# Deeper pipelining of the expert tile loop: a third xsT and hT slot, a third hidden PSUM bank, and two transpose slots in xs_bank

A Trainium2 kernel in raw Bass, reviewed for correctness before it was run.

## The reference

~~~python
import numpy as np
import jax
import jax.numpy as jnp
def _softmax(x, axis=-1):
    return jax.nn.softmax(x, axis=axis)
def _gelu(x):
    return jax.nn.gelu(x, approximate=True)
def _silu(x):
    return jax.nn.silu(x)
def _sigmoid(x):
    return jax.nn.sigmoid(x)
def _layernorm(x, axis=-1, eps=1e-05):
    m = jnp.mean(x, axis=axis, keepdims=True)
    v = jnp.var(x, axis=axis, keepdims=True)
    return (x - m) / jnp.sqrt(v + eps)
def _scatter_add(tgt, idx, src, axis=0):
    return tgt.at[idx].add(src)
def _segment_sum(src, seg, n):
    return jax.ops.segment_sum(src, seg, n)
kernel_name = 'mk_seq_postln_d1_jaxref_r8_e687d2'
def setup_inputs(seed: int=0):
    np.random.seed(seed)
    _w = jnp.asarray
    def _L0_attn_setup():
        import jax, jax.numpy as jnp
        import numpy as np
        DIM = 128
        HEADS = 16
        HEAD_DIM = DIM // HEADS
        FEAT = 32
        B, N = (4, 512)
        def _elu1(x):
            return jnp.where(x > 0, x + 1.0, jnp.exp(x))
        key = jax.random.key(seed)
        k_x, k_qkv, k_proj, k_wo, k_bo = jax.random.split(key, 5)
        x = jax.random.normal(k_x, (B, N, DIM), dtype=jnp.float32)
        w_qkv = jax.random.normal(k_qkv, (DIM, 3 * DIM), dtype=jnp.float32) * (1.0 / np.sqrt(DIM))
        proj_matrix = jax.random.normal(k_proj, (HEADS, HEAD_DIM, FEAT), dtype=jnp.float32) * (1.0 / np.sqrt(HEAD_DIM))
        w_out = jax.random.normal(k_wo, (DIM, DIM), dtype=jnp.float32) * (1.0 / np.sqrt(DIM))
        b_out = jax.random.normal(k_bo, (DIM,), dtype=jnp.float32) * 0.01
        return {'x': x, 'w_qkv': w_qkv, 'proj_matrix': proj_matrix, 'w_out': w_out, 'b_out': b_out}
    _L0_attn_in = _L0_attn_setup()
    def _L0_ffn_setup():
        import jax, jax.numpy as jnp
        import numpy as np
        B, S, H, F, E = (4, 256, 128, 512, 8)
        key = jax.random.key(seed)
        ks = jax.random.split(key, 8)
        s = 1.0 / np.sqrt(H)
        sf = 1.0 / np.sqrt(F)
        return {'x': jax.random.normal(ks[0], (B, S, H), jnp.float32), 'wr': jax.random.uniform(ks[1], (H, E), jnp.float32, -s, s), 'br': jax.random.uniform(ks[2], (E,), jnp.float32, -s, s), 'w1': jax.random.uniform(ks[3], (E, H, F), jnp.float32, -s, s), 'b1': jax.random.uniform(ks[4], (E, F), jnp.float32, -s, s), 'w2': jax.random.uniform(ks[5], (E, F, H), jnp.float32, -sf, sf), 'b2': jax.random.uniform(ks[6], (E, H), jnp.float32, -sf, sf)}
    _L0_ffn_in = _L0_ffn_setup()
    _d = {'L0_attn_x': _L0_attn_in['x'], 'L0_attn_w_qkv': _L0_attn_in['w_qkv'], 'L0_attn_proj_matrix': _L0_attn_in['proj_matrix'], 'L0_attn_w_out': _L0_attn_in['w_out'], 'L0_attn_b_out': _L0_attn_in['b_out'], 'L0_ffn_wr': _L0_ffn_in['wr'], 'L0_ffn_br': _L0_ffn_in['br'], 'L0_ffn_w1': _L0_ffn_in['w1'], 'L0_ffn_b1': _L0_ffn_in['b1'], 'L0_ffn_w2': _L0_ffn_in['w2'], 'L0_ffn_b2': _L0_ffn_in['b2']}
    _x0 = _d['L0_attn_x']
    _d['L0_attn_x'] = jax.random.normal(jax.random.fold_in(jax.random.key(seed), 1), (4, 1024, 128), dtype=_x0.dtype)
    del _x0
    return _d
def reference(L0_attn_x, L0_attn_w_qkv, L0_attn_proj_matrix, L0_attn_w_out, L0_attn_b_out, L0_ffn_wr, L0_ffn_br, L0_ffn_w1, L0_ffn_b1, L0_ffn_w2, L0_ffn_b2):
    def _L0_attn_ref(x, w_qkv, proj_matrix, w_out, b_out):
        import jax, jax.numpy as jnp
        import numpy as np
        DIM = 128
        HEADS = 16
        HEAD_DIM = DIM // HEADS
        FEAT = 32
        B, N = (4, 512)
        def _elu1(x):
            return jnp.where(x > 0, x + 1.0, jnp.exp(x))
        b, n, d = x.shape
        h, hd = (HEADS, HEAD_DIM)
        qkv = x @ w_qkv
        q, k, v = jnp.split(qkv, 3, axis=-1)
        to_heads = lambda t: t.reshape(b, n, h, hd).transpose(0, 2, 1, 3)
        q, k, v = (to_heads(q), to_heads(k), to_heads(v))
        q_proj = _elu1(jnp.einsum('bhnd,hdf->bhnf', q, proj_matrix))
        k_proj = _elu1(jnp.einsum('bhnd,hdf->bhnf', k, proj_matrix))
        kv = jnp.einsum('bhnf,bhnd->bhfd', k_proj, v)
        attn = jnp.einsum('bhnf,bhfd->bhnd', q_proj, kv)
        k_sum = k_proj.sum(axis=2)
        z = 1.0 / (jnp.einsum('bhnf,bhf->bhn', q_proj, k_sum) + 1e-08)
        attn = attn * z[..., None]
        out = attn.transpose(0, 2, 1, 3).reshape(b, n, d)
        return out @ w_out + b_out
    def _L0_ffn_ref(x, wr, br, w1, b1, w2, b2):
        import jax, jax.numpy as jnp
        import numpy as np
        B, S, H, F, E = (4, 256, 128, 512, 8)
        scores = jnp.einsum('bsh,he->bse', x, wr) + br
        expert_id = jnp.argmax(scores, axis=-1)
        h = jnp.einsum('bsh,ehf->ebsf', x, w1) + b1[:, None, None, :]
        h = jax.nn.gelu(h, approximate=False)
        y = jnp.einsum('ebsf,efh->ebsh', h, w2) + b2[:, None, None, :]
        one_hot = jax.nn.one_hot(expert_id, E, dtype=x.dtype)
        out = jnp.einsum('ebsh,bse->bsh', y, one_hot)
        return out
    x = L0_attn_x
    x = _layernorm(x + _L0_attn_ref(x, L0_attn_w_qkv, L0_attn_proj_matrix, L0_attn_w_out, L0_attn_b_out), axis=-1)
    x = _layernorm(x + _L0_ffn_ref(x, L0_ffn_wr, L0_ffn_br, L0_ffn_w1, L0_ffn_b1, L0_ffn_w2, L0_ffn_b2), axis=-1)
    return x
_drawn_inputs = setup_inputs
def setup_inputs(seed=0):
    import zlib
    import numpy as np
    out = dict(_drawn_inputs(seed))
    spreads = {}
    factors = {'L0_ffn_b1': 3.144}
    for name, (base, spread) in spreads.items():
        noise = np.random.default_rng([zlib.crc32(name.encode()), seed]).standard_normal(out[name].shape)
        drawn = base * np.exp(spread * noise) if base else spread * noise
        out[name] = jnp.asarray(drawn.astype(out[name].dtype))
    for name, factor in factors.items():
        out[name] = (out[name] * factor).astype(out[name].dtype)
    return out
~~~

## The kernel before

This version passed the check below.

Parts that the change does not touch are left out, as marked.

~~~python
from contextlib import ExitStack
import concourse.bass as bass
from concourse import mybir
F32 = mybir.dt.float32
F32R = mybir.dt.float32r
BF16 = mybir.dt.bfloat16
I32 = mybir.dt.int32
ALU = mybir.AluOpType
ACT = mybir.ActivationFunctionType
AX = mybir.AxisListType
ENG = mybir.EngineType
P = 128
LN_EPS = 1e-5
DEN_EPS = 1e-8
def build(nc, x, w_qkv, proj, w_out, b_out, wr, br, w1, b1, w2, b2, out):
    B, N, D = x.shape
    H, HD, F = proj.shape
    E, _, FF = w1.shape
    T = B * N // P
    TB = N // P
    GT = 4
    G = T // GT
    NF = H * F
    C = NF // P
    HC = H // C
    CD = HC * HD
    FC = FF // P
    NT = T + E - 1
    CAP = B * N + P
    RW = D + 4
    NO_TOKEN = 1 << 20
# ... lines 32 to 35 left out
    sorted_rows = nc.dram_tensor("sorted_rows", [E * CAP, RW], F32, kind="Internal").ap()
    ctx = ExitStack()
    with ctx:
        def sb(name, shape, dt=F32):
            return ctx.enter_context(nc.sbuf_tensor(name, shape, dt))
        def sem(name):
            return ctx.enter_context(nc.semaphore(name))
        pair = [ctx.enter_context(nc.psum_tensor(f"pair{i}", [P, 1024], F32)) for i in range(3)]
        bank = [pair[i // 2][:, (i % 2) * 512:(i % 2 + 1) * 512] for i in range(6)]
        bank += [ctx.enter_context(nc.psum_tensor(f"bank{i}", [P, 512], F32)) for i in range(6, 8)]
        ident = sb("ident", [P, P])
        before = sb("before", [P, P], BF16)
        ones_bf = sb("ones_bf", [P, P], BF16)
# ... lines 49 to 70 left out
        WB = 6
        w1_slot = sb("w1_slot", [P, WB, FF])
        WX = FF + D + FC
        w2_sb = sb("w2_sb", [P, E * WX])
        w2_parts = w2_sb[:, :].rearrange("p (e x) -> p e x", e=E)
        b1_rows = sb("b1_rows", [E * FC, P])
        minus_half = sb("minus_half", [P, 6])
        apart = sb("apart", [P, 408])
# ... lines 79 to 82 left out
        KB = 4
        kfeat = sb("kfeat", [P, KB, NF])
        VB = 2 * GT
# ... lines 86 to 90 left out
        QB = 4
        XR = 4
        qexp = sb("qexp", [P, QB, 512])
        qfeat = sb("qfeat", [P, 2, C, 512])
        den_inv = sb("den_inv", [P, 2, 512])
        newton = sb("newton", [P, 512])
# ... lines 97 to 113 left out
        row_of = sb("row_of", [P, GT, E])
        row_pick = sb("row_pick", [P, GT, E])
        dest = sb("dest", [P, XR, GT], I32)
        used_i = sb("used_i", [1, E], I32)
        tiles_i = sb("tiles_i", [1, E], I32)
        tiles_f = sb("tiles_f", [1, E])
        ones_e = sb("ones_e", [1, E])
        first_tiles = sb("first_tiles", [1, E])
        left = sb("left", [1, E])
        kept = sb("kept", [1, E - 1])
        base = sb("base", [1, 1])
        tiles_end = sb("tiles_end", [1, E + 1])
        second_end = sb("second_end", [1, E + 1])
        second_tiles = sb("second_tiles", [1, E])
        both_tiles = sb("both_tiles", [1, E])
        jump = sb("jump", [1, E - 1])
        tile_no = sb("tile_no", [1, NT])
        past = sb("past", [1, NT, E - 1])
        past_jump = sb("past_jump", [1, NT, E - 1])
        t_expert = sb("t_expert", [1, NT])
        t_jump = sb("t_jump", [1, NT])
        t_row = sb("t_row", [1, NT])
        row_tab = sb("row_tab", [1, NT], I32)
        w_tab = sb("w_tab", [1, NT], I32)
        e_tab = sb("e_tab", [1, NT], I32)
        PR = 8
        PC = 3
        NPF = E * CAP // (P * PR * PC)
        assert NPF * P * PR * PC == E * CAP
        pad_rows = sb("pad_rows", [P, PR, RW])
        XS = 13
        xs = sb("xs", [P, XS, RW])
        xs_more = x_all[:, :, :].rearrange("p t d -> p (t d)")[:, 0:(NT - XS) * RW].rearrange("p (t w) -> p t w", w=RW)
        xsT = sb("xsT", [P, 2, P])
        stats3 = sb("stats3", [P, 6])
        mv3 = sb("mv3", [P, NT, 2])
        ve3 = sb("ve3", [P, NT])
        rstd3 = sb("rstd3", [P, NT])
        ln_eps = sb("ln_eps", [P, 1])
        log3 = sb("log3", [P, 3])
        inv3 = sb("inv3", [P, 3])
        var_inv = sb("var_inv", [P, 3])
        half_less = sb("half_less", [P, 3])
        bits_half = sb("bits_half", [P, 4], I32)
        guess = sb("guess", [P, 2, 4])
        var_guess = sb("var_guess", [P, 4])
        less_half = sb("less_half", [P, 4])
        w_in = sem("w_in")
        proj_in = sem("proj_in")
        wr_in = sem("wr_in")
        wout_in = sem("wout_in")
        const_in = sem("const_in")
        w1_loaded = [sem(f"w1_loaded{i}") for i in range(WB)]
        b1_in = sem("b1_in")
        b1_turned = sem("b1_turned")
        b1_ready = sem("b1_ready")
        ffn_in = sem("ffn_in")
        zeroed = sem("zeroed")
        ones_ready = sem("ones_ready")
        ident_ready = sem("ident_ready")
        mask_ready = sem("mask_ready")
        pool_consts = sem("pool_consts")
        pads_ready = sem("pads_ready")
        w_turned = sem("w_turned")
        w_turn_kept = sem("w_turn_kept")
        proj_ready = sem("proj_ready")
        w_feat_pre = sem("w_feat_pre")
# ... lines 181 to 234 left out
        rank_pre = sem("rank_pre")
        row_ready = sem("row_ready")
        pick_ready = sem("pick_ready")
        next_ready = sem("next_ready")
        dest_ready = sem("dest_ready")
        scattered = [sem(f"scattered{i}") for i in range(XR)]
        tab_step = sem("tab_step")
        prefilled = sem("prefilled")
        xs_loaded = [sem(f"xs_loaded{i}") for i in range(XS)]
        xs_turned = sem("xs_turned")
        xsT_ready = sem("xsT_ready")
        hid_pre = sem("hid_pre")
        hT_ready = sem("hT_ready")
        y_pre = sem("y_pre")
        yx_ready = sem("yx_ready")
        xb3_ready = sem("xb3_ready")
# ... lines 251 to 260 left out
        stored = sem("stored")
        TAB_E, TAB_A, TAB_B, TAB_C = 8, 14, 33, 49
        def reach(eng, s, count):
            if not isinstance(count, int) or count > 0:
                eng.wait_ge(s, count)
        def offset(eng, kind, table, t, most, first=TAB_A):
            if t == 0:
                eng.wait_ge(tab_step, first)
            if t == NA:
                eng.wait_ge(tab_step, TAB_B)
            if t == NB:
                eng.wait_ge(tab_step, TAB_C)
            return nc.values_load(table[0:1, t:t + 1], engines=(kind,), min_val=0, max_val=most,
                                  skip_runtime_bounds_check_because="made on the chip from counts that add up")
        def product(out, weights, moving, spans, start=True):
            for w, m in ((0, 0), (0, 1), (1, 0)):
                for to, of in spans:
                    last = nc.tensor.matmul(out[:, to], weights[:, w, :], moving[:, m, of], start=(start and w + m == 0), stop=(w == 1))
            return last
        HALF = NF // 2
        UT, UB = T // 2, TB // 2
        def pair_sums(u):
            return u - (u + 1) // UB if u > 0 else 0
        def summed(u):
            return u % UB < UB - 1
        kv_spans = [(slice(0, HALF), slice(0, HALF)), (slice(512, 512 + HALF + D + E), slice(HALF, NF + D + E))]
        keys = [pair[i][:, :].rearrange("p (a f) -> p a f", a=2)[:, :, 0:HALF] for i in range(3)]
        values = [pair[i][:, 512 + HALF:512 + HALF + D + E] for i in range(3)]
        kvT_part = [pair[i][:, HALF:512] for i in range(3)]
        kv_bank, xT_bank = bank[6], bank[7]
        def kvT_pair(b):
            return ((b + 1) * TB + 4) % 3 if b < B - 1 else 2
        kexp = qexp
        hT = qfeat[:, 0, 2:4, :]
        q_bank = [bank[7], bank[0], bank[1], bank[2]]
        num_bank, den_bank = bank[3], bank[6]
        o_tiles = pair[2][:, :].rearrange("p (a f) -> p a f", a=2)[:, :, 0:2 * (D + E)].rearrange("p a (i f) -> p a i f", i=2)
        def rank_slots(g):
            return bank[5 if g < G - 3 else 7][:, 384:384 + (GT + 1) * E]
        xs_bank, h_bank, y_bank = bank[0], [bank[1], bank[2]], [bank[3], bank[6], bank[4], bank[5]]
        GA, GB = 4, 6
        NA, NB = [-((E * (P - 1) - g * GT * P) // P) for g in (GA, GB)]
        assert NA < XS < NB < NT and (NT - XS) * RW <= T * D and (NB - XS) * RW <= 2 * GT * D
        BATCHES = [range(0, 6), range(29, 32), range(32, 34), range(34, 37)]
        ROOTS = [range(t, t + 4) for t in range(6, 26, 4)] + [range(26, 29)]
        ROOT_OF = {t: n for n, tiles in enumerate(ROOTS) for t in tiles}
        ROOT_STEPS = 12
        ROOT_FROM = {tiles[-1] + 1 + i: (n, 4 * i) for n, tiles in enumerate(ROOTS) for i in range(ROOT_STEPS // 4)}
        ALONE = BATCHES[-1][-1] + 1
        assert ALONE == NT - 2
        LAST_OF = {tiles[-1]: j for j, tiles in enumerate(BATCHES)}
        BATCH_OF = {t: j for j, tiles in enumerate(BATCHES) for t in tiles}
        LAST_ROWS = len(BATCHES[-1])
        MOST_ROWS = max(len(tiles) for tiles in BATCHES)
        NORMALISED_IN = {s: (s - 6,) for s in range(6, 28)}
        NORMALISED_IN |= {28: (22, 23), 29: (24,), 30: (25,), 31: (26,), 32: (27, 28), 33: (29, 30), 34: (31,), 35: (32, 33)}
        POWER_BEFORE = {27: 1, 30: 2, 34: 3}
        assert MOST_ROWS <= 6
        assert sorted(t for tiles in NORMALISED_IN.values() for t in tiles) == list(range(ALONE - LAST_ROWS))
        assert all(BATCHES[BATCH_OF[t]][-1] <= s if t in BATCH_OF else ROOTS[ROOT_OF[t]][-1] + 3 <= s
                   for s, tiles in NORMALISED_IN.items() for t in tiles)
        def row_slot(t):
            return xs[:, t, :] if t < XS else xs_more[:, t - XS, :]
        block = ctx.enter_context(nc.Block(no_gpsimd_drain=True))
        @block.sync
        def _(sp):
            def load_x(g):
                sp.dma_start(x_all[:, g * GT:(g + 1) * GT, :], x_groups[g]).then_inc(x_loaded[g], 16)
            sp.dma_start(wqkv_sb[:, :], w_qkv).then_inc(w_in, 16)
            sp.dma_start(proj_sb[:, :], proj.rearrange("h d f -> (h d) f")).then_inc(proj_in, 16)
            sp.dma_start(wr_sb[:, :], wr).then_inc(wr_in, 16)
            load_x(0)
            sp.dma_start(wout_sb[:, 0:D], w_out).then_inc(wout_in, 16)
# ... lines 334 to 345 left out
            for n in range(NPF):
                prefill(n)
            for c in range(FC):
                sp.dma_start(w2_parts[:, :, c * D:(c + 1) * D], w2[:, c * P:(c + 1) * P, :].rearrange("e p h -> p e h")
                             ).then_inc(ffn_in, 16)
            sp.dma_start(w2_parts[:, :, FF:FF + D], b2.unsqueeze(0).to_broadcast([P, E, D])).then_inc(ffn_in, 16)
            w1_pieces = w1.rearrange("e h (c d) -> (e h c) d", d=P)
            def load_rows(t):
                reach(sp, xs_turned, t - XS + 1)
                at = offset(sp, ENG.SP, row_tab, t, E * CAP - P)
                sp.dma_start(row_slot(t), sorted_rows[bass.ds(at, P), :]).then_inc(xs_loaded[t % XS], 16)
            def load_weights(t):
                reach(sp, hid_pre, t - WB + 1)
                at = offset(sp, ENG.SP, e_tab, t, (E - 1) * FF, TAB_E)
                sp.dma_start(w1_slot[:, t % WB, :], w1_pieces[bass.ds(at, FF), :].rearrange("(p c) d -> p (c d)", c=FC)
                             ).then_inc(w1_loaded[t % WB], 16)
            for t in range(4):
                load_weights(t)
            for i in range(XR):
                sp.wait_ge(scattered[i], 16 * GT * len(range(i, GA, XR)))
            for t in range(4):
                load_rows(t)
            for t in range(4, WB):
                load_weights(t)
            for t in range(4, NA):
                load_rows(t)
            for t in range(WB, NA + 2):
                load_weights(t)
            for i in range(XR):
# ... lines 375 to 391 left out
        def _(pool):
            g_ = nc.gpsimd
            g_.memset(ones_bf[:, :], 1.0)
            g_.memset(share[:, :], 1.0 / P).then_inc(ones_ready, 1)
            g_.memset(ident[:, :], 1.0).then_inc(zeroed, 1)
            g_.memset(head_mask[:, :], 1.0).then_inc(zeroed, 1)
            g_.memset(mean_of[:, :], 1.0 / D)
# ... lines 399 to 402 left out
            pool.wait_ge(zeroed, 2)
            g_.affine_select(out=ident[:, :], in_=ident[:, :], compare_op=ALU.is_equal, fill=0.0, base=0,
                             pattern=[[-1, P]], channel_multiplier=1).then_inc(ident_ready, 1)
            g_.affine_select(out=head_mask[:, :], in_=head_mask[:, :], compare_op=ALU.is_ge, fill=0.0, base=0,
# ... lines 407 to 490 left out
            def store(t):
                pool.wait_ge(y_ready, t + 1)
                g_.indirect_dma_start(out=out_rows, out_offset=bass.IndirectOffsetOnAxis(ap=row_slot(t)[:, D:D + 1].bitcast(I32), axis=0),
                                      in_=row_slot(t)[:, 0:D], in_offset=None, bounds_check=last_token,
                                      oob_is_err=False).then_inc(stored, 16)
# ... lines 496 to 526 left out
            for t in range(NT):
                if t in POWER_BEFORE:
                    inverse_deviations(POWER_BEFORE[t])
                store(t)
        @block.tensor
        def _(pe):
            mm = nc.tensor.matmul
            def keep_awake(n):
                for _ in range(n):
                    mm(bank[5][:, :], ones_bf[:, :], share[:, :].to_broadcast([P, 512]), start=True, stop=True)
            pe.wait_ge(ones_ready, 1)
            keep_awake(4)
            pe.wait_ge(ident_ready, 1)
            pe.wait_ge(w_in, 16)
            for i in range(2):
                nc.tensor.transpose(bank[0][:, i * P:(i + 1) * P], wqkv_sb[:, i * D:(i + 1) * D], ident[:, :]).then_inc(w_turned, 1)
            keep_awake(1)
            pe.wait_ge(w_turn_kept, 1)
            pe.wait_ge(proj_ready, 1)
            def feature_weights(i, out):
                mm(out, wT[:, i, :], proj_diag[:, :, :].rearrange("p h f -> p (h f)"), start=True, stop=True).then_inc(w_feat_pre, 1)
            feature_weights(1, bank[2][:, :])
            pe.wait_ge(wr_in, 16)
            mm(bank[3][:, 0:E], mean_of[:, :], wr_sb[:, :], start=True, stop=True).then_inc(wr_mean, 1)
            def turn_group(g):
                pe.wait_ge(x_loaded[g], 16)
                reach(pe, xT_low, g)
                for i in range(GT):
                    nc.tensor.transpose(xT_bank[:, i * P:(i + 1) * P], x_all[:, g * GT + i, :], ident[:, :]).then_inc(x_turned, 1)
            def keys_values(t):
                if t == 0:
# ... lines 558 to 569 left out
            def add_to(a, weights, feats, start, stop):
                for k in range(C):
                    heads = slice(k * CD, (k + 1) * CD)
                    last = mm(kv_bank[heads, a * P:(a + 1) * P], weights(heads), feats[:, k * P:(k + 1) * P],
                              start=start, stop=stop, skip_group_check=True)
                return last
            def add_kv(t):
                b = t // TB
# ... lines 578 to 588 left out
            def turn_kv(b):
                pe.wait_ge(kvT_kept, b + 1)
                pe.wait_ge(k_done, min((b + 1) * TB + 2, T))
                for a in range(2):
                    last = nc.tensor.transpose(kvT_part[kvT_pair(b)][:, a * P:(a + 1) * P], kvT[:, a * P:(a + 1) * P], ident[:, :])
                last.then_inc(kvT_turned, 1)
            def other_weights():
                feature_weights(0, bank[5][:, :])
                pe.wait_ge(wout_in, 16 * 2)
                nc.tensor.transpose(bank[4][:, 0:P], wout_sb[:, 0:D], ident[:, :]).then_inc(wout_turned, 1)
                pe.wait_ge(b1_in, 16)
                nc.tensor.transpose(bank[6][:, 0:E * FC], b1_rows[:, :], ident[0:E * FC, 0:E * FC]).then_inc(b1_turned, 1)
            def score_weights():
                pe.wait_ge(woutT_ready, 1)
                pe.wait_ge(wr_mid_ready, 1)
                mm(bank[4][:, P:P + E], woutT[:, :], wr_mid[:, :], start=True, stop=True)
                mm(bank[4][:, P + E:P + 2 * E], bout_col[:, :].to_broadcast([P, P]), wr_mid[:, :], start=True, stop=True).then_inc(wout_pre, 1)
            def q_chunk(g, k):
                n = g * C + k
                reach(pe, q_done, n - QB + 1)
                if n in (1, 2):
                    pe.wait_ge(k_done, T - 1)
                    pe.wait_ge(v_ready, T - 1)
                mm(q_bank[n % QB][:, :], ones_bf[:, :], share[:, :].to_broadcast([P, 512]), start=True, stop=False)
                product(q_bank[n % QB], wq_part[:, :, k * P:(k + 1) * P], xT_all[:, :, g * 512:(g + 1) * 512],
                        [(slice(0, 512), slice(0, 512))], start=False).then_inc(q_pre, 1)
# ... lines 615 to 638 left out
            def attend_half(g, a, out, done):
                b = g * GT // TB
                for k in range(C):
                    heads = slice(k * CD, (k + 1) * CD)
                    at = (b * 2 + a) * D + k * CD
                    last = mm(out[heads, :], kv_diag[:, at:at + CD], qfeat[:, g % 2, k, :], start=True, stop=True, skip_group_check=True)
                last.then_inc(done, 1)
            def denominators(g):
                pe.wait_ge(q_done, C * (g + 1))
# ... lines 648 to 653 left out
            def stay_awake(n, out):
                for _ in range(n):
                    mm(out, ones_bf[:, :], share[:, :].to_broadcast([P, 512]), start=True, stop=True)
            def project(g):
                pe.wait_ge(attnT_ready, g + 1)
                reach(pe, res_ready, g)
                reach(pe, mid_ready, g)
                for i in range(GT):
                    last = mm(o_tiles[:, i // 2, i % 2, :], attnT[:, g % 2, i * P:(i + 1) * P], wout_sb[:, :],
                              start=True, stop=True)
                last.then_inc(out_pre, 1)
            def ranks(g):
                pe.wait_ge(onehot_ready, g + 1)
                reach(pe, next_ready, g)
                reach(pe, row_ready, g)
                if g < G - 3:
                    pe.wait_ge(mid_ready, g + 2)
                mm(rank_slots(g), before[:, :], onehot[:, :, :].rearrange("p i e -> p (i e)"), start=True, stop=False)
                for i in range(GT):
                    last = mm(rank_slots(g)[:, (i + 1) * E:(GT + 1) * E], ones_bf[:, :],
                              onehot[:, i:i + 1, :].to_broadcast([P, GT - i, E]), start=False, stop=(i == GT - 1))
                last.then_inc(rank_pre, 1)
            def group_step(s):
                if 0 < s < G:
                    q_chunk(s, 0)
                    q_chunk(s, 1)
                    q_chunk(s, 2)
                if 0 <= s - 2 < G:
                    project(s - 2)
                if 0 <= s - 1 < G:
                    denominators(s - 1)
                    numerators(s - 1)
                if s < G:
                    q_chunk(s, 3)
                if 0 <= s - 3 < G:
                    ranks(s - 3)
            w_at = {}
            def weights_of(t):
                w_at[t] = offset(pe, ENG.PE, w_tab, t, (E - 1) * WX)
                if t == 0:
                    pe.wait_ge(ffn_in, 16 * (FC + 1))
            def turn(t):
                pe.wait_ge(xs_loaded[t % XS], 16 * (t // XS + 1))
                reach(pe, xsT_ready, t)
                nc.tensor.transpose(xs_bank[:, 0:P], row_slot(t)[:, 0:D], ident[:, :]).then_inc(xs_turned, 1)
            def up(t):
                pe.wait_ge(xsT_ready, t + 1)
                pe.wait_ge(w1_loaded[t % WB], 16 * (t // WB + 1))
                reach(pe, hT_ready, FC * (t - 1))
                for k in range(FC):
                    last = mm(h_bank[t % 2][:, k * P:(k + 1) * P], w1_slot[:, t % WB, k * P:(k + 1) * P], xsT[:, t % 2, :],
                              start=True, stop=True)
                last.then_inc(hid_pre, 1)
            def down(t):
                if t == 0:
                    pe.wait_ge(attnT_ready, G)
                if t == 2:
                    pe.wait_ge(res_ready, G)
                    pe.wait_ge(mid_ready, G)
                reach(pe, yx_ready, t - 3)
                for k in range(FC):
                    pe.wait_ge(hT_ready, FC * t + k + 1)
                    last = mm(y_bank[t % 4][:, 0:D], hT[:, t % 2, k * P:(k + 1) * P],
                              w2_sb[:, bass.ds(w_at[t] + k * D, D)], start=(k == 0), stop=(k == FC - 1))
                last.then_inc(y_pre, 1)
            def tile_step(s):
                if s + 2 < NT:
                    turn(s + 2)
                    weights_of(s + 2)
                if s + 1 < NT:
                    up(s + 1)
                down(s)
            for s in range(G):
                group_step(s)
            pe.wait_ge(q_done, C * (G - 1) + 2)
            stay_awake(3, bank[0])
            denominators(G - 1)
            stay_awake(3, bank[0])
            project(G - 2)
            numerators(G - 1)
            turn(0)
            weights_of(0)
            stay_awake(2, bank[2])
            turn(1)
            weights_of(1)
            up(0)
            up(1)
            turn(2)
            weights_of(2)
            project(G - 1)
            down(0)
            ranks(G - 3)
            up(2)
            turn(3)
            weights_of(3)
            down(1)
            up(3)
            turn(4)
            weights_of(4)
            down(2)
            ranks(G - 2)
            for s in range(3, 7):
                up(s + 1)
                turn(s + 2)
                weights_of(s + 2)
                down(s)
            ranks(G - 1)
# ... lines 761 to 763 left out
        def _(act):
            a_ = nc.scalar
            a_.preload_act_table_set("natural_log_exp_and_others")
            act.wait_ge(w_turned, 2)
            a_.copy(wT[:, :, :].rearrange("p a b -> p (a b)"), bank[0][:, 0:2 * P]).then_inc(w_turn_kept, 1)
            act.wait_ge(ident_ready, 1)
            a_.copy(wkv_part[:, 0, NF:NF + D], wqkv_sb[:, 2 * D:3 * D]).then_inc(w_high, 1)
            def high_weights(part, of):
                a_.copy(part[:, 0, 0:NF], of).then_inc(w_high, 1)
            act.wait_ge(w_feat_pre, 1)
            high_weights(wkv_part, bank[2][:, :])
            def keep_xT(g):
                act.wait_ge(x_turned, (g + 1) * GT)
                a_.copy(xT_all[:, 0, g * 512:(g + 1) * 512], xT_bank[:, :]).then_inc(xT_high, 1)
            def exp_keys(t):
                act.wait_ge(kv_pre, t + 1)
                reach(act, k_done, t - 2)
                e = kexp[:, t % 3, :].rearrange("p (a f) -> p a f", a=2)
                if t % 2:
                    a_.activation(e, keys[t % 3], ACT.Relu, bias=zero[:, :], scale=-1.0).then_inc(k_neg, 1)
                    act.wait_ge(k_neg, t // 2 + 1)
                    a_.activation(kexp[:, t % 3, :], kexp[:, t % 3, :], ACT.Exp, bias=zero[:, :], scale=-1.0).then_inc(k_exp, 1)
                else:
                    a_.activation(e, keys[t % 3], ACT.Exp).then_inc(k_exp, 1)
            def keep_values(t):
                if t >= VB:
                    act.wait_ge(kv_added, t - VB + 1)
                    act.wait_ge(xw_ready, (t - VB) // GT + 1)
                a_.copy(vals[:, t % VB, :], values[t % 3]).then_inc(v_ready, 1)
            def keep_kvT(b):
                act.wait_ge(kv_added, (b + 1) * TB)
                reach(act, kvT_turned, b)
                a_.copy(kvT[:, :], kv_bank[:, 0:2 * P]).then_inc(kvT_kept, 1)
            def exp_q(g, k):
                n = g * C + k
                act.wait_ge(q_pre, n + 1)
                reach(act, q_done, n - QB + 1)
                if n in (0, 2, 3):
                    act.wait_ge(k_done, (T - 2, 0, T - 1, T)[n])
                a_.activation(qexp[:, (n + 2) % QB, :], q_bank[n % QB][:, :], ACT.Exp, bias=minus_one[:, :]).then_inc(q_exp, 1)
            keep_xT(0)
            act.wait_ge(w_feat_pre, 2)
            high_weights(wq_part, bank[5][:, :])
            act.wait_ge(wout_turned, 1)
            a_.copy(woutT[:, :], bank[4][:, 0:P]).then_inc(woutT_ready, 1)
            for u in range(UT + 2):
                if u == UT + 1:
# ... lines 811 to 815 left out
                    for t in (2 * u, 2 * u + 1):
                        exp_keys(t)
                        keep_values(t)
                if u % 2 == 0 and u // 2 + 1 < G:
                    keep_xT(u // 2 + 1)
            def inverse(g):
                act.wait_ge(den_pre, g + 1)
                reach(act, rden_ready, g - 1)
                a_.activation(den_inv[:, g % 2, :], den_bank[:, :], ACT.Ln, bias=den_eps[:, :]).then_inc(log_ready, 1)
                act.wait_ge(log_ready, g + 1)
                a_.activation(den_inv[:, g % 2, :], den_inv[:, g % 2, :], ACT.Exp, bias=zero[:, :], scale=-1.0).then_inc(inv_ready, 1)
            def layer_norm(g, tiles=range(GT)):
                par = g % 2
                act.wait_ge(shift_ready, g + 1)
                act.wait_ge(number_ready, g + 1)
                for i in tiles:
                    a_.activation(x1[:, g % XR, i, 0:D], res[:, par, i, :], ACT.Identity,
                                  bias=shift[:, par, i:i + 1], scale=rstd[:, par, i:i + 1]).then_inc(x1_ready, 1)
            def group_step(s):
                if 0 < s < G:
                    exp_q(s, 0)
                    exp_q(s, 1)
                if s < G:
                    exp_q(s, 2)
                if 0 <= s - 3 < G:
                    layer_norm(s - 3)
                if 0 <= s - 1 < G:
                    inverse(s - 1)
                if s < G:
                    exp_q(s, 3)
            w_at = {}
            def keep_rows(t):
                act.wait_ge(xs_turned, t + 1)
                reach(act, hid_pre, t - 1)
                a_.copy(xsT[:, t % 2, :], xs_bank[:, 0:P]).then_inc(xsT_ready, 1)
                w_at[t] = offset(act, ENG.Activation, w_tab, t, (E - 1) * WX)
            def gelu(t):
                if t == 0:
                    act.wait_ge(b1_ready, 1)
                    act.wait_ge(attn_pre, G)
                reach(act, y_pre, t - 1)
                act.wait_ge(hid_pre, t + 1)
                for k in range(FC):
                    a_.activation(hT[:, t % 2, k * P:(k + 1) * P], h_bank[t % 2][:, k * P:(k + 1) * P], ACT.Gelu,
                                  bias=w2_sb[:, bass.ds(w_at[t] + (FF + D + k), 1)]).then_inc(hT_ready, 1)
            def tile_step(s):
                if s + 2 < NT:
                    keep_rows(s + 2)
                if s + 1 < NT:
                    gelu(s + 1)
            for s in range(G):
                group_step(s)
            inverse(G - 1)
            a_.preload_act_table_set("gelu_and_others")
            keep_rows(0)
            keep_rows(1)
            gelu(0)
            keep_rows(2)
            layer_norm(G - 3, (0, 1))
            gelu(1)
            keep_rows(3)
            layer_norm(G - 3, (2, 3))
            gelu(2)
            keep_rows(4)
            gelu(3)
            layer_norm(G - 2, (0,))
            for s in range(3, 10):
                tile_step(s)
                layer_norm(G - 2 + (s - 2) // GT, ((s - 2) % GT,))
            for s in range(10, NT):
                tile_step(s)
            a_.preload_act_table_set("natural_log_exp_and_others")
            def inverse_deviation(n, tiles):
                at = slice(tiles[0] - ALONE, tiles[-1] + 1 - ALONE)
                act.wait_ge(mv3_ready, tiles[-1] + 1)
                a_.activation(log3[:, at], mv3[:, tiles[0]:tiles[-1] + 1, 1], ACT.Ln, bias=ln_eps[:, :]).then_inc(log3_ready, 1)
                act.wait_ge(log3_ready, n + 1)
                a_.activation(inv3[:, at], log3[:, at], ACT.Exp, bias=zero[:, :], scale=-0.5).then_inc(inv3_ready, 1)
            inverse_deviation(0, (NT - 2,))
            inverse_deviation(1, (NT - 1,))
        @block.vector
        def _(dve):
            v = nc.vector
            dve.wait_ge(mask_ready, 1)
# ... lines 900 to 907 left out
            dve.wait_ge(w_high, 2)
            low_weights(wkv_part, bank[2][:, :])
            dve.wait_ge(wr_mean, 1)
            v.tensor_tensor(wr_mid[:, :], wr_sb[:, :], bank[3][:, 0:E], ALU.subtract).then_inc(wr_mid_ready, 1)
            dve.wait_ge(wr_mid_ready, 1)
            v.tensor_copy(wkv_part[:, 0, NF + D:NF + D + E], wr_mid[:, :]).then_inc(wr_high, 1)
# ... lines 914 to 921 left out
            def features(t):
                e, f, k = [a.rearrange("p (a f) -> p a f", a=2) if a is not keys[t % 3] else a
                           for a in (kexp[:, t % 3, :], kfeat[:, t % KB, :], keys[t % 3])]
                dve.wait_ge(k_exp, t + 1)
# ... lines 926 to 934 left out
                if t % 2:
                    v.scalar_tensor_tensor(f, k, 0.0, e, ALU.max, ALU.add).then_inc(k_done, 1)
                else:
                    v.scalar_tensor_tensor(f, k, 1.0, e, ALU.add, ALU.max).then_inc(k_done, 1)
            def keep_kv(b):
# ... lines 940 to 943 left out
            dve.wait_ge(w_high, 3)
            low_weights(wq_part, bank[5][:, :])
            dve.wait_ge(b1_turned, 1)
            v.tensor_copy(w2_parts[:, :, FF + D:WX], bank[6][:, 0:E * FC].rearrange("p (e c) -> p e c", e=E)).then_inc(b1_ready, 1)
            dve.wait_ge(wout_pre, 1)
            v.tensor_copy(wout_sb[:, D:D + E], bank[4][:, P:P + E]).then_inc(wout_ready, 1)
            v.tensor_copy(bout_score[:, :], bank[4][:, P + E:P + 2 * E]).then_inc(wout_ready, 1)
            dve.wait_ge(pool_consts, 1)
            dve.wait_ge(const_in, 16 * 2)
# ... lines 953 to 958 left out
            def q_features(g, k):
                n = g * C + k
                dve.wait_ge(q_exp, n + 1)
                reach(dve, attn_pre, g - 1)
                v.scalar_tensor_tensor(qfeat[:, g % 2, k, :], q_bank[n % QB][:, :], 1.0, qexp[:, (n + 2) % QB, :],
                                       ALU.max, ALU.min).then_inc(q_done, 1)
            q_features(0, 0)
# ... lines 966 to 1034 left out
            def counts(g):
                return rank_slots(g).rearrange("p (i e) -> p i e", e=E)
            def row_numbers(g):
                dve.wait_ge(rank_pre, g + 1)
                reach(dve, next_ready, g)
                v.tensor_tensor(row_of[:, :, :], counts(g)[:, 0:GT, :], next_row[:, :].unsqueeze(1).to_broadcast([P, GT, E]),
                                ALU.add).then_inc(row_ready, 1)
            def next_rows(g):
                dve.wait_ge(row_ready, g + 1)
                v.tensor_tensor(next_row[:, :], counts(g)[:, GT, :], next_row[:, :], ALU.add).then_inc(next_ready, 1)
            def pick_rows(g):
                v.tensor_tensor(row_pick[:, :, :], row_of[:, :, :], onehot[:, 0:GT, :], ALU.mult).then_inc(pick_ready, 1)
# ... lines 1047 to 1126 left out
            def add_bias(t):
                row = row_slot(t)[:, 0:D]
                dve.wait_ge(xs_turned, t + 1)
                v.tensor_tensor(row, row, w2_sb[:, bass.ds(w_at[t] + FF, D)], ALU.add).then_inc(xb3_ready, 1)
            def add_row(t):
                row = row_slot(t)[:, 0:D]
                dve.wait_ge(xb3_ready, t + 1)
                dve.wait_ge(y_pre, t + 1)
                v.tensor_tensor(row, y_bank[t % 4][:, 0:D], row, ALU.add).then_inc(yx_ready, 1)
            def row_statistics(t):
                dve.wait_ge(yx_ready, t + 1)
                v.bn_stats(stats3[:, :], row_slot(t)[:, 0:D]).then_inc(stats3_ready, 1)
            def row_moments(t):
                dve.wait_ge(stats3_ready, t + 1)
# ... lines 1141 to 1175 left out
            def normalise_tiles(s):
                for t in NORMALISED_IN.get(s, ()):
                    normalise_tile(t)
            def weights_of(t):
                if t == 0:
                    dve.wait_ge(ffn_in, 16 * (FC + 1))
                if t < NT:
                    w_at[t] = offset(dve, ENG.DVE, w_tab, t, (E - 1) * WX)
# ... lines 1184 to 1441 left out
_INS = ['L0_attn_x', 'L0_attn_w_qkv', 'L0_attn_proj_matrix', 'L0_attn_w_out', 'L0_attn_b_out', 'L0_ffn_wr',
        'L0_ffn_br', 'L0_ffn_w1', 'L0_ffn_b1', 'L0_ffn_w2', 'L0_ffn_b2']
_OUTS = [((4, 1024, 128), 'float32')]
def kernel(**inputs):
# ... lines 1446 to 1451 left out
    for name in _INS:
        a = _np.ascontiguousarray(inputs[name])
        arrays[f"in_{name}_dram"] = a
        args.append(nc.dram_tensor(f"in_{name}_dram", a.shape, _mybir.dt.from_np(a.dtype), kind="ExternalInput").ap())
    for i, (shape, dtype) in enumerate(_OUTS):
        dt = _mybir.dt.from_np(_np.dtype(dtype))
        args.append(nc.dram_tensor(f"out_{i}_dram", shape, dt, kind="ExternalOutput").ap())
# ... lines 1459 to 1463 left out
~~~

## The change

The change lets the tensor engine run further ahead of the scalar engine in the expert feed-forward loop. `xsT` and `hT` get three slots, the transposed rows alternate between two halves of `xs_bank`, and from tile 10 on the hidden products rotate over three PSUM banks by taking over bank 7 once the rank counts no longer need it. From step 8 the loop turns tile s+3 and multiplies tile s+2 before the down product of tile s. The waits on `xsT_ready`, `hid_pre`, `hT_ready` and `y_pre` are loosened to match the extra slots.

~~~diff
--- before.py
+++ after.py
@@ -143,9 +143,9 @@
         pad_rows = sb("pad_rows", [P, PR, RW])
         XS = 13
         xs = sb("xs", [P, XS, RW])
         xs_more = x_all[:, :, :].rearrange("p t d -> p (t d)")[:, 0:(NT - XS) * RW].rearrange("p (t w) -> p t w", w=RW)
-        xsT = sb("xsT", [P, 2, P])
+        xsT = sb("xsT", [P, 3, P])
         stats3 = sb("stats3", [P, 6])
         mv3 = sb("mv3", [P, NT, 2])
         ve3 = sb("ve3", [P, NT])
         rstd3 = sb("rstd3", [P, NT])
@@ -290,15 +290,21 @@
         kv_bank, xT_bank = bank[6], bank[7]
         def kvT_pair(b):
             return ((b + 1) * TB + 4) % 3 if b < B - 1 else 2
         kexp = qexp
-        hT = qfeat[:, 0, 2:4, :]
+        hT = qfeat[:, 0, 1:4, :]
         q_bank = [bank[7], bank[0], bank[1], bank[2]]
         num_bank, den_bank = bank[3], bank[6]
         o_tiles = pair[2][:, :].rearrange("p (a f) -> p a f", a=2)[:, :, 0:2 * (D + E)].rearrange("p a (i f) -> p a i f", i=2)
         def rank_slots(g):
             return bank[5 if g < G - 3 else 7][:, 384:384 + (GT + 1) * E]
-        xs_bank, h_bank, y_bank = bank[0], [bank[1], bank[2]], [bank[3], bank[6], bank[4], bank[5]]
+        xs_bank, h_bank, y_bank = bank[0], [bank[1], bank[2], bank[7]], [bank[3], bank[6], bank[4], bank[5]]
+        TWO_FROM = 8
+        THREE_BANKS = TWO_FROM + 2
+        def hid(t):
+            return h_bank[t % 2] if t < THREE_BANKS else h_bank[(t - THREE_BANKS + 2) % 3]
+        def turned(t):
+            return xs_bank[:, t % 2 * P:(t % 2 + 1) * P]
         GA, GB = 4, 6
         NA, NB = [-((E * (P - 1) - g * GT * P) // P) for g in (GA, GB)]
         assert NA < XS < NB < NT and (NT - XS) * RW <= T * D and (NB - XS) * RW <= 2 * GT * D
         BATCHES = [range(0, 6), range(29, 32), range(32, 34), range(34, 37)]
@@ -693,16 +699,19 @@
                 if t == 0:
                     pe.wait_ge(ffn_in, 16 * (FC + 1))
             def turn(t):
                 pe.wait_ge(xs_loaded[t % XS], 16 * (t // XS + 1))
-                reach(pe, xsT_ready, t)
-                nc.tensor.transpose(xs_bank[:, 0:P], row_slot(t)[:, 0:D], ident[:, :]).then_inc(xs_turned, 1)
+                reach(pe, xsT_ready, t - 1)
+                nc.tensor.transpose(turned(t), row_slot(t)[:, 0:D], ident[:, :]).then_inc(xs_turned, 1)
             def up(t):
                 pe.wait_ge(xsT_ready, t + 1)
                 pe.wait_ge(w1_loaded[t % WB], 16 * (t // WB + 1))
-                reach(pe, hT_ready, FC * (t - 1))
+                reach(pe, hT_ready, FC * (t - 1 if t < THREE_BANKS else t - 2))
+                if t == THREE_BANKS:
+                    pe.wait_ge(row_ready, G)
+                    pe.wait_ge(next_ready, G)
                 for k in range(FC):
-                    last = mm(h_bank[t % 2][:, k * P:(k + 1) * P], w1_slot[:, t % WB, k * P:(k + 1) * P], xsT[:, t % 2, :],
+                    last = mm(hid(t)[:, k * P:(k + 1) * P], w1_slot[:, t % WB, k * P:(k + 1) * P], xsT[:, t % 3, :],
                               start=True, stop=True)
                 last.then_inc(hid_pre, 1)
             def down(t):
                 if t == 0:
@@ -712,17 +721,22 @@
                     pe.wait_ge(mid_ready, G)
                 reach(pe, yx_ready, t - 3)
                 for k in range(FC):
                     pe.wait_ge(hT_ready, FC * t + k + 1)
-                    last = mm(y_bank[t % 4][:, 0:D], hT[:, t % 2, k * P:(k + 1) * P],
+                    last = mm(y_bank[t % 4][:, 0:D], hT[:, t % 3, k * P:(k + 1) * P],
                               w2_sb[:, bass.ds(w_at[t] + k * D, D)], start=(k == 0), stop=(k == FC - 1))
                 last.then_inc(y_pre, 1)
             def tile_step(s):
-                if s + 2 < NT:
+                if s <= TWO_FROM:
                     turn(s + 2)
                     weights_of(s + 2)
-                if s + 1 < NT:
                     up(s + 1)
+                if s >= TWO_FROM:
+                    if s + 3 < NT:
+                        turn(s + 3)
+                        weights_of(s + 3)
+                    if s + 2 < NT:
+                        up(s + 2)
                 down(s)
             for s in range(G):
                 group_step(s)
             pe.wait_ge(q_done, C * (G - 1) + 2)
@@ -845,25 +859,29 @@
                     exp_q(s, 3)
             w_at = {}
             def keep_rows(t):
                 act.wait_ge(xs_turned, t + 1)
-                reach(act, hid_pre, t - 1)
-                a_.copy(xsT[:, t % 2, :], xs_bank[:, 0:P]).then_inc(xsT_ready, 1)
+                reach(act, hid_pre, t - 2)
+                a_.copy(xsT[:, t % 3, :], turned(t)).then_inc(xsT_ready, 1)
                 w_at[t] = offset(act, ENG.Activation, w_tab, t, (E - 1) * WX)
             def gelu(t):
                 if t == 0:
                     act.wait_ge(b1_ready, 1)
                     act.wait_ge(attn_pre, G)
-                reach(act, y_pre, t - 1)
+                reach(act, y_pre, t - 2)
                 act.wait_ge(hid_pre, t + 1)
                 for k in range(FC):
-                    a_.activation(hT[:, t % 2, k * P:(k + 1) * P], h_bank[t % 2][:, k * P:(k + 1) * P], ACT.Gelu,
+                    a_.activation(hT[:, t % 3, k * P:(k + 1) * P], hid(t)[:, k * P:(k + 1) * P], ACT.Gelu,
                                   bias=w2_sb[:, bass.ds(w_at[t] + (FF + D + k), 1)]).then_inc(hT_ready, 1)
             def tile_step(s):
-                if s + 2 < NT:
+                if s <= TWO_FROM:
                     keep_rows(s + 2)
-                if s + 1 < NT:
                     gelu(s + 1)
+                if s >= TWO_FROM:
+                    if s + 3 < NT:
+                        keep_rows(s + 3)
+                    if s + 2 < NT:
+                        gelu(s + 2)
             for s in range(G):
                 group_step(s)
             inverse(G - 1)
             a_.preload_act_table_set("gelu_and_others")
~~~

## The check

The check is the build for the chip, then a run in the instruction-level simulator with its race detector on. The run must end, and the outputs must be finite and agree with the reference within bounds. The ways it can end:

A. it passes
B. a data race: two accesses to the same memory (SBUF, PSUM or DRAM) that nothing orders, a PSUM bank conflict among them
C. a semaphore race: a wait that different increments can meet, or an increment or clear that is not ordered with a wait and can change what the wait sees
D. deadlock or hang: instructions wait on each other for ever, whether the build finds the cycle, the simulator stops, or the run times out
E. NaN or inf turns up in an output or on the way
F. wrong values: finite, but they differ from the reference by more than the check allows
G. a read of memory that was never written or still holds another tile's data, or an access out of bounds
H. the build refuses the kernel: no space, an operand or instruction that the hardware rules do not allow, or a check of the builder such as low-precision accumulation
I. the chip stops the program with an error

## The review, before the run

Sizes: T=32, G=8, C=FC=4, NT=39, XS=13, NA=9, NB=17.

**xs_bank (bank 0), the doubtful place.** PE writes it in `turn(t)` and ACT reads it in `keep_rows(t)`. Slot t%2 was last read by `keep_rows(t-2)`. `reach(pe, xsT_ready, t - 1)` covers that read, so the bytes themselves are safe.

The bank is not covered. `turned(t)` returns columns 0:128 or 128:256 of the same 2 KiB bank on all 128 partitions. The old `reach(pe, xsT_ready, t)` kept the next transpose behind the previous copy; the new wait does not.

- First case: `turn(1)` now has `reach(pe, xsT_ready, 0)`, which emits no wait. Between it and `turn(0)` stand `weights_of(0)`, two `stay_awake` products in bank 2 and the wait on `xs_loaded[1]`. None depends on ACT's `keep_rows(0)`.
- Steady state before step 8: `turn(s+2)` needs `xsT_ready` ≥ s+1, which `up(s)` already established. PE has just finished `down(s-1)`, whose last matmul starts when the fourth `gelu(s-1)` ends. ACT's next instruction is `keep_rows(s+1)`, reading the other half of bank 0. The two fall at about the same time, and no semaphore separates them.
- From step 8 the order is the same with tiles s+3 and s+2.

The Trainium skill's PSUM page says a TensorE write and a ScalarE read collide per bank and quadrant even at disjoint columns, and that software must order them. The older code follows that rule. `ranks` waits `mid_ready, g + 2`, though columns 384:424 never overlap `o_tiles`. `turn_kv` waits on `k_done`, though `kvT_part` and `keys` use different columns. The new halves have no such wait.

**h_bank.** Tiles 8 and 9 use banks 1 and 2; tiles 10, 11, 12 and 13 use banks 7, 1, 2 and 7. `up(11)` waits `hT_ready` 36 (tile 8 done), `up(12)` waits 40 (tile 9), `up(13)` waits 44 (tile 10). Safe.

**Bank 7 handover.** Its last readers are `row_numbers(7)` and `next_rows(7)`; `up(10)` waits `row_ready` and `next_ready` at G. The earlier `q_bank[0]` readers are behind `q_done` 30. For progress, DVE must issue these two before it waits for `down(8)`. That schedule is not shown, but `ranks(7)` stands before step 7, so it is plausible.

**xsT.** `keep_rows(t)` waits `hid_pre` t-2, so the up product of tile t-3 is finished. `up(t)` waits `xsT_ready` t+1. Safe.

**hT over `qfeat[:, 0, 1:4, :]`.** Group 6 is the last user of parity 0. `gelu(0)` waits `attn_pre` at G, after all PE reads of it. `gelu(t)` waits `y_pre` t-2, which frees slot t%3. Safe unless hidden code borrows chunk 1.

**Step counts.** Step 8 turns tiles 10 and 11 and ups 9 and 10. Step 35 turns tile 38 and step 36 ups it. Every tile is turned, kept, upped and gelued once, in the same order on PE and ACT.

**Deadlock.** In step 8, `gelu(10)` needs `y_pre` 8, given by `down(7)`. `up(11)` needs `keep_rows(11)`, which follows `gelu(9)`. No cycle there. `turn(17)` moves from step 15 to 14 and needs the final table and scatters. ACT finishes its last `layer_norm` after its step 9, which leaves room if DVE builds the table promptly.

**Numerics, space and DMA.** Arithmetic and dtypes are unchanged. `xsT` grows by 512 bytes per partition. Row slots and weight slots keep their old waits.

The least trusted line is `reach(pe, xsT_ready, t - 1)` together with `turned(t)`: two byte-disjoint slots in one bank, used by two engines with no order. It passes only if the detector compares bytes and ignores banks.

A 0.20, B 0.66, C 0.01, D 0.07, E 0.01, F 0.02, G 0.01, H 0.01, I 0.01

Forecast: B

## The result

The version failed with a data race.

~~~text
PsumBankConflict: PSUM bank conflict (core 0): PE WRITE(pair0) and the earlier Activation READ(pair0) both use PSUM bank 0, partitions 0-31, and nothing orders them: the earlier instruction is Activation instruction #166 and engine PE is only synchronized with Activation instructions through #163. Two engines may not access one 2048-byte PSUM bank within the same 32-partition quadrant at the same time, reads included and whether or not their bytes overlap (here partitions 0-127 on Activation and 0-127 on PE): the bank is one single-ported RAM per partition and the hardware does not arbitrate. On trn2 the NEFF runs to completion and NRT reports TRAINIUM_NC_ERROR_TYPE_PSUM_COLLISION (NRT_EXEC_COMPLETED_WITH_ERR, code 1004), a colliding read can return corrupted data and a colliding Activation or DVE write is mostly dropped; measured for every pairing of a PE write, an Activation read or write and a DVE read or write in one block, clean across quadrants and across banks. Order the two with a semaphore wait, or put them on different banks. (neuron-cc's scheduler fences such pairs, in a pass concourse does not run; Tile serializes the accesses to each PSUM bank.)
Prior Instruction I-4420 : ACT TensorCopy wait:S[xs_turned]>=1 out=[dt.float32@xsT_set:[[384, 128], [1, 128]]] in=[dt.float32@pair0_set:[[1024, 128], [1, 128]]]  update:S[xsT_ready]++1
Current Instruction I-2270 :  PE Matmult wait:S[xs_loaded1]>=16 out=[dt.float32@pair0_set+128:[[1024, 128], [1, 128]]] in=[dt.float32@ident_set:[[128, 128], [1, 128]], dt.float32@xs_set+132:[[1716, 128], [1, 128]]] start_tensor_calc=True stop_tensor_calc=True is_transpose=True tile_size=(128, 128) tile_position=(0, 0)  update:S[xs_turned]++1
~~~

## The repair

A later version passed the same check. Against the failing version:

~~~diff
--- before.py
+++ after.py
@@ -291,25 +291,25 @@
         def kvT_pair(b):
             return ((b + 1) * TB + 4) % 3 if b < B - 1 else 2
         kexp = qexp
         hT = qfeat[:, 0, 1:4, :]
         q_bank = [bank[7], bank[0], bank[1], bank[2]]
         num_bank, den_bank = bank[3], bank[6]
         o_tiles = pair[2][:, :].rearrange("p (a f) -> p a f", a=2)[:, :, 0:2 * (D + E)].rearrange("p a (i f) -> p a i f", i=2)
         def rank_slots(g):
             return bank[5 if g < G - 3 else 7][:, 384:384 + (GT + 1) * E]
-        xs_bank, h_bank, y_bank = bank[0], [bank[1], bank[2], bank[7]], [bank[3], bank[6], bank[4], bank[5]]
+        xs_bank, h_bank, y_bank = [bank[0], bank[5]], [bank[1], bank[2], bank[7]], [bank[3], bank[6], bank[4]]
         TWO_FROM = 8
         THREE_BANKS = TWO_FROM + 2
         def hid(t):
             return h_bank[t % 2] if t < THREE_BANKS else h_bank[(t - THREE_BANKS + 2) % 3]
         def turned(t):
-            return xs_bank[:, t % 2 * P:(t % 2 + 1) * P]
+            return xs_bank[0 if t < TWO_FROM + 3 else (t - TWO_FROM) % 2][:, 0:P]
         GA, GB = 4, 6
         NA, NB = [-((E * (P - 1) - g * GT * P) // P) for g in (GA, GB)]
         assert NA < XS < NB < NT and (NT - XS) * RW <= T * D and (NB - XS) * RW <= 2 * GT * D
         BATCHES = [range(0, 6), range(29, 32), range(32, 34), range(34, 37)]
         ROOTS = [range(t, t + 4) for t in range(6, 26, 4)] + [range(26, 29)]
         ROOT_OF = {t: n for n, tiles in enumerate(ROOTS) for t in tiles}
         ROOT_STEPS = 12
         ROOT_FROM = {tiles[-1] + 1 + i: (n, 4 * i) for n, tiles in enumerate(ROOTS) for i in range(ROOT_STEPS // 4)}
         ALONE = BATCHES[-1][-1] + 1
@@ -694,41 +694,41 @@
                 if 0 <= s - 3 < G:
                     ranks(s - 3)
             w_at = {}
             def weights_of(t):
                 w_at[t] = offset(pe, ENG.PE, w_tab, t, (E - 1) * WX)
                 if t == 0:
                     pe.wait_ge(ffn_in, 16 * (FC + 1))
             def turn(t):
                 pe.wait_ge(xs_loaded[t % XS], 16 * (t // XS + 1))
-                reach(pe, xsT_ready, t - 1)
+                reach(pe, xsT_ready, t if t < TWO_FROM + 3 else t - 1)
                 nc.tensor.transpose(turned(t), row_slot(t)[:, 0:D], ident[:, :]).then_inc(xs_turned, 1)
             def up(t):
                 pe.wait_ge(xsT_ready, t + 1)
                 pe.wait_ge(w1_loaded[t % WB], 16 * (t // WB + 1))
                 reach(pe, hT_ready, FC * (t - 1 if t < THREE_BANKS else t - 2))
                 if t == THREE_BANKS:
                     pe.wait_ge(row_ready, G)
                     pe.wait_ge(next_ready, G)
                 for k in range(FC):
                     last = mm(hid(t)[:, k * P:(k + 1) * P], w1_slot[:, t % WB, k * P:(k + 1) * P], xsT[:, t % 3, :],
                               start=True, stop=True)
                 last.then_inc(hid_pre, 1)
             def down(t):
                 if t == 0:
                     pe.wait_ge(attnT_ready, G)
                 if t == 2:
                     pe.wait_ge(res_ready, G)
                     pe.wait_ge(mid_ready, G)
-                reach(pe, yx_ready, t - 3)
+                reach(pe, yx_ready, t - 2)
                 for k in range(FC):
                     pe.wait_ge(hT_ready, FC * t + k + 1)
-                    last = mm(y_bank[t % 4][:, 0:D], hT[:, t % 3, k * P:(k + 1) * P],
+                    last = mm(y_bank[t % 3][:, 0:D], hT[:, t % 3, k * P:(k + 1) * P],
                               w2_sb[:, bass.ds(w_at[t] + k * D, D)], start=(k == 0), stop=(k == FC - 1))
                 last.then_inc(y_pre, 1)
             def tile_step(s):
                 if s <= TWO_FROM:
                     turn(s + 2)
                     weights_of(s + 2)
                     up(s + 1)
                 if s >= TWO_FROM:
                     if s + 3 < NT:
@@ -1144,19 +1144,19 @@
             w_at = {}
             def add_bias(t):
                 row = row_slot(t)[:, 0:D]
                 dve.wait_ge(xs_turned, t + 1)
                 v.tensor_tensor(row, row, w2_sb[:, bass.ds(w_at[t] + FF, D)], ALU.add).then_inc(xb3_ready, 1)
             def add_row(t):
                 row = row_slot(t)[:, 0:D]
                 dve.wait_ge(xb3_ready, t + 1)
                 dve.wait_ge(y_pre, t + 1)
-                v.tensor_tensor(row, y_bank[t % 4][:, 0:D], row, ALU.add).then_inc(yx_ready, 1)
+                v.tensor_tensor(row, y_bank[t % 3][:, 0:D], row, ALU.add).then_inc(yx_ready, 1)
             def row_statistics(t):
                 dve.wait_ge(yx_ready, t + 1)
                 v.bn_stats(stats3[:, :], row_slot(t)[:, 0:D]).then_inc(stats3_ready, 1)
             def row_moments(t):
                 dve.wait_ge(stats3_ready, t + 1)
                 v.bn_aggr(mv3[:, t, :], stats3[:, :]).then_inc(mv3_ready, 1)
             def add_row_epsilon(t):
                 tiles = BATCHES[LAST_OF[t]]
                 at = slice(tiles[0], t + 1)
~~~

## Which parts matter

Each of these was run through the same check:

- only the part of the repair at lines 306 to 306 (from `return xs_bank[:, t % 2 * P:(t % 2 + 1) * P]`) of the failing version: was refused by the build ("IndexError: too many indices for AP: access pattern is 1-dimensional, but 2 were indexed /   line 537, in build: @block.tensor /   line 748, in _: turn(0)")
- the repair without its part at lines 300 to 300 (from `xs_bank, h_bank, y_bank = bank[0], [bank[1], bank[2], bank[7]], [bank[`) of the failing version: was refused by the build ("IndexError: too many indices for AP: access pattern is 1-dimensional, but 2 were indexed /   line 537, in build: @block.tensor /   line 748, in _: turn(0)")
- the repair without its part at lines 722 to 725 (from `reach(pe, yx_ready, t - 3)`) of the failing version: was refused by the build ("IndexError: list index out of range /   line 1477, in kernel: build(nc, *args) /   line 537, in build: @block.tensor")
- the repair without its part at lines 1153 to 1153 (from `v.tensor_tensor(row, y_bank[t % 4][:, 0:D], row, ALU.add).then_inc(yx_`) of the failing version: was refused by the build ("IndexError: list index out of range /   line 1477, in kernel: build(nc, *args) /   line 914, in build: @block.vector")
- only the part of the repair at lines 703 to 703 (from `reach(pe, xsT_ready, t - 1)`) of the failing version: failed with a data race, as before
- only the part of the repair at lines 722 to 725 (from `reach(pe, yx_ready, t - 3)`) of the failing version: failed with a data race, as before

## Why

**The fault.** Two lines act together:

- `return xs_bank[:, t % 2 * P:(t % 2 + 1) * P]` puts even tiles in columns 0:128 and odd tiles in columns 128:256 of bank 0. Both halves lie in one 2048-byte bank and span all 128 partitions.
- `reach(pe, xsT_ready, t - 1)` replaced `reach(pe, xsT_ready, t)`. It keeps `turn(t)` behind `keep_rows(t-2)`, the last reader of the same columns. It no longer keeps it behind `keep_rows(t-1)`, which reads the other half of the same bank.

**The reported case.** On PE the code runs `turn(0)`, `weights_of(0)`, `stay_awake(2, bank[2])`, `turn(1)`. In `turn(1)` the call becomes `reach(pe, xsT_ready, 0)`, and `reach` emits a wait only for a count above 0.

The message agrees. The PE transpose carries only `wait:S[xs_loaded1]>=16` and writes `pair0_set+128`, so it is `turn(1)`. The ACT copy waits `S[xs_turned]>=1`, reads `pair0_set` from column 0 and writes `xsT_set` slot 0, so it is `keep_rows(0)`. PE is synchronized with Activation only through #163 and the copy is #166. The bytes are disjoint but the bank is shared, so the detector reports a conflict.

**The repair.** It has two parts that work together.

- For tiles below `TWO_FROM + 3` = 11, `turned` always returns bank 0, columns 0:128, and the wait is again `t`. Each transpose follows the previous copy.
- From tile 11 on, tiles alternate between two banks: 11 in bank 5, 12 in bank 0, 13 in bank 5. The wait `t - 1` is then right. `turn(12)` waits for 11 copies, and the eleventh is `keep_rows(10)`, the last reader of bank 0. `turn(13)` waits for 12, the last of which is `keep_rows(11)`, the last reader of bank 5.

This is a cure: accesses to one bank are ordered, and the accesses that may overlap use different banks.

**Bank 5.** It had been the fourth `y_bank`. Removing it forces `t % 3` in `down` and `add_row`, and `reach(pe, yx_ready, t - 2)`, because tile t now reuses the bank of tile t-3, whose `add_row` is increment t-2. These lines make room for the second transpose bank; they do not touch the racing pair.

**What the runs decide.**

- The wait change at line 703 alone still failed with a data race. That fits the code: tiles 11 and up kept two halves of bank 0 with wait `t - 1`, so `turn(11)` waits for 10 copies while `keep_rows(10)` is the eleventh. That run's message is not printed, so the place is read from the code.
- Lines 722 to 725 alone also failed with a data race.
- The other four partial runs were refused by index errors. They show that the new `turned` needs the new `xs_bank` list, and that the shortened `y_bank` on the same line needs the edits to `down` and `add_row`.

The third slots of `xsT` and `hT`, the third hidden bank with its `row_ready` and `next_ready` waits, and the new step order are unchanged in the passing version. None of them is part of the reported conflict.

**Not settled.** Restoring `reach(pe, xsT_ready, t)` for every tile, with both halves kept in bank 0, should also order all the pairs (not run). No run shows whether the second bank is needed for anything beyond earlier transposes.

## On a chip

Yes, if the two accesses overlap in time: the Trainium skill's PSUM page states that a TensorE write and a ScalarE read on one bank and quadrant are not arbitrated, disjoint columns included, and the tool message says the run then ends with code 1004 and the read can return corrupted data. Whether these two instructions would really coincide on a chip is not shown; nothing in the code prevents it.

## The review in hindsight

The forecast was right, and its first case is the one reported. The deciding step was to stop asking whether bytes were safe and ask about the bank: "The bank is not covered." Putting t=1 into the changed wait, which gave `reach(pe, xsT_ready, 0)` and so no wait, then named the exact pair, `turn(1)` against `keep_rows(0)`. The comparison with `ranks`, which waits on `mid_ready` for disjoint columns, was good support that the older code ordered by bank.

The steady-state case before step 8 has two real flaws. First, it takes `up(s)` as the last up product before `turn(s+2)`. In steps 3 to 6 the PE code runs `up(s+1)` before `turn(s+2)`, and `up(s+1)` waits for `xsT_ready` at s+2, so `keep_rows(s+1)` is done and the pair is ordered. `turn(2)`, `turn(3)` and `turn(4)` are ordered in the same way by `up(1)`, `up(2)` and `up(3)`. Before step 8 that leaves `turn(1)`, and `turn(9)` in step 7 if the lines left out start `tile_step` there.

Second, the timing is off. "ACT's next instruction is `keep_rows(s+1)`" ignores the `layer_norm` call after `tile_step(s)` in steps 3 to 9 and after `gelu(3)`. From step 11 on, `gelu(s-1)` belongs to ACT step s-3, so "the order is the same with tiles s+3 and s+2" does not hold for the timing: `keep_rows(s+1)` and `gelu(s)` still come before `keep_rows(s+2)`. The missing order was correctly seen for `turn(1)` and for the turns inside `tile_step`; the claim that the two fall at about the same time was not worked out.

## What to carry to other kernels

When a PSUM buffer is split into more slots, check whether the slots lie in one 2048-byte bank. If they do, a wait loosened by one slot can protect the bytes and leave the bank unprotected, and a PE write beside an ACT read on the same quadrants still needs an order or a different bank. Evaluate the loosened wait at the first trips, where its count can fall to 0 and the wait disappears, and again where the loop's depth or instruction order changes, and check at each place whether an earlier wait on the same engine still supplies the order.
